# A change to a kernel

A Trainium2 kernel in Tile. Each change is traced through the code before it is run; then its result is given, and at the end why.

## The inputs

From the reference program:

~~~python
kernel_name = 'mk_conv_seq_d4_conv_nchw128_e1eb27'
~~~

The reference program's inputs, by name, type and shape:

~~~text
x: float32 [4, 128, 64, 64]
L0_conv_q_w: float32 [128, 128]
L0_conv_q_b: float32 [128]
L0_conv_v_w: float32 [128, 128]
L0_conv_v_b: float32 [128]
L0_conv_lw1_w: float32 [32, 128]
L0_conv_lw1_b: float32 [32]
L0_conv_lw2_w: float32 [1, 32]
L0_conv_lw2_b: float32 [1]
L0_conv_bw1_w: float32 [32, 128]
L0_conv_bw1_b: float32 [32]
L0_conv_bw2_w: float32 [1, 32]
L0_conv_bw2_b: float32 [1]
L0_conv_lin_w: float32 [128, 128, 3, 3]
L0_conv_lin_b: float32 [128]
L1_conv_W_in: float32 [128, 256]
L1_conv_K_conv: float32 [128, 1, 3, 3]
L1_conv_b_conv: float32 [128]
L1_conv_gamma: float32 [128]
L1_conv_beta: float32 [128]
L1_conv_W_dt: float32 [128, 136]
L1_conv_b_dt: float32 [136]
L1_conv_W_dtr: float32 [8, 128]
L1_conv_b_dtr: float32 [128]
L1_conv_A_log: float32 [128, 64]
L1_conv_D_param: float32 [128]
L1_conv_W_out: float32 [128, 128]
L2_conv_Wf: float32 [1, 128]
L2_conv_bf: float32 [1]
L2_conv_Wg: float32 [1, 128]
L2_conv_bg: float32 [1]
L2_conv_Wh: float32 [128, 128]
L2_conv_bh: float32 [128]
L3_conv_Win: float32 [512, 128]
L3_conv_conv_w: float32 [256, 1, 4]
L3_conv_conv_b: float32 [256]
L3_conv_Wx: float32 [40, 256]
L3_conv_Wdt: float32 [256, 8]
L3_conv_bdt: float32 [256]
L3_conv_A_log: float32 [256, 16]
L3_conv_D: float32 [256]
L3_conv_Wout: float32 [128, 256]
L3_conv_gn_w: float32 [128]
L3_conv_gn_b: float32 [128]
~~~

## The kernel

This version passes the check below. Parts that the changes do not touch are left out, as marked.

~~~python
from contextlib import ExitStack
import concourse.bass as bass
import concourse.tile as tile
from concourse import mybir
# ... lines 5 to 11 stand in the diff
PSUM = bass.MemoryType.PSUM
DRAM = bass.MemoryType.DRAM
P = 128
IMG = 64
L = IMG * IMG
PADW = IMG + 2
NB = 512
# ... lines 19 to 22 left out
class Queue:
    def __init__(self):
        self.run, self.runs = [], []
    def __len__(self):
        return len(self.run) + sum(len(r) for r in self.runs)
    def add(self, *runs):
        self.runs += [list(r) for r in runs]
    def first(self, *runs):
        self.runs[:0] = [list(r) for r in runs]
    def step(self):
        if not self.run:
            self.run = self.runs.pop(0)
        self.run.pop(0)()
    def steps(self, left):
        for _ in range(-(-len(self) // left)):
            self.step()
# ... lines 39 to 46 left out
class Net:
    def __init__(self, ctx, tc, ins, out):
        self.tc, self.nc, self.ins, self.out = tc, tc.nc, ins, out
        self.B = ins["x"].shape[0]
        self.const = ctx.enter_context(tc.tile_pool(name="const", bufs=1))
        dram = ctx.enter_context(tc.tile_pool(name="dram", bufs=1, space=DRAM))
        self.x3 = dram.tile([P, self.B * L], F32, name="x3", tag="x3")
        self.T = 1024
        self.c1 = dram.tile([ins["A_log"].shape[1], L], F32, name="c1", tag="c1")
        self.c3 = dram.tile([ins["A_log3"].shape[2], 2, self.T], F32, name="c3", tag="c3")
        self.x1 = dram.tile([P, L], F32, name="x1", tag="x1")
        self.norms = dram.tile([1, L], F32, name="norms", tag="norms")
        self.y3 = dram.tile([P, self.B * L], F32, name="y3", tag="y3")
        self.shared()
    def pool(self, name, bufs, psum=False):
        if psum:
            return self.tc.tile_pool(name=name, bufs=bufs, space=PSUM)
        return self.tc.tile_pool(name=name, bufs=bufs)
    def load(self, pool, name, src, shape=None):
# ... lines 66 to 81 left out
    def row_sum(self, pool, src, n, tag):
        part = pool.tile([P, n // IMG], F32, name=f"{tag}p", tag=f"{tag}p")
# ... lines 84 to 125 left out
    def shared(self):
        nc, const = self.nc, self.const
        self.ident = const.tile([P, P], F32, name="ident", tag="ident")
        make_identity(nc, self.ident)
# ... lines 130 to 135 left out
    def weights012(self, pool):
# ... lines 137 to 144 left out
        M = self.ins["lw1_wT"].shape[1]
        self.w1_T = pool.tile([P, 2 * M], F32, name="w1_T", tag="w1_T")
        self.w1_b = pool.tile([2 * M, 1], F32, name="w1_b", tag="w1_b")
        self.w2 = pool.tile([2 * M, 2], F32, name="w2", tag="w2")
        nc.vector.memset(self.w2, 0.0)
        for i, n in enumerate(("lw", "bw")):
            r = slice(i * M, (i + 1) * M)
            nc.sync.dma_start(out=self.w1_T[:, r], in_=self.ins[f"{n}1_wT"])
            nc.sync.dma_start(out=self.w1_b[r, :], in_=self.ins[f"{n}1_b"])
            nc.sync.dma_start(out=self.w2[r, i : i + 1], in_=self.ins[f"{n}2_wT"])
# ... lines 155 to 158 left out
        self.quarter = pool.tile([P, 1], F32, name="quarter", tag="quarter")
        nc.vector.memset(self.quarter, 1.0 / 32)
        self.A1 = self.neg_exp(pool, "A1", self.A_log, [P, self.A_log.shape[1]])
# ... lines 162 to 172 stand in the diff
        self.b_cd = pool.tile([NS + R, 1], F32, name="b_cd", tag="b_cd")
        nc.sync.dma_start(out=self.b_cd[0:NS, :], in_=self.ins["b_dt_bc"][NS : 2 * NS, :])
        nc.sync.dma_start(out=self.b_cd[NS:, :], in_=self.ins["b_dt_r"])
        self.W_dtr2 = pool.tile([P, P], F32, name="W_dtr2", tag="W_dtr2")
        nc.sync.dma_start(out=self.W_dtr2[NS : NS + R, :], in_=self.ins["W_dtr"])
        self.diagD1 = self.diagonals(pool, "diagD1", self.D_param, 1)[:, 0, :]
        self.W_inc = pool.tile([P, P], F32, name="W_inc", tag="W_inc")
        mean = pool.tile([P, 1], F32, name="W_mean", tag="W_mean")
# ... lines 181 to 188 stand in the diff
        NT = L // P
        U = NT // 2
        S = NCH * U
        LAG = U + 2
        with self.pool("l0", 1) as big, self.pool("l0t", 2) as tmp, self.pool("l0a", LAG + 3) as ap, \
# ... lines 194 to 198 left out
            def misc(name, rows=P):
                return ps1.tile([rows, NB], F32, name=name, tag="misc")
            def row(name, bufs=2, rows=P):
                return tmp.tile([rows, NB], F32, name=name, tag=name, bufs=bufs)
            def pair():
                return ps2.tile([P, 2, NB], F32, name="lg", tag="lg")
            for c in range(NCH):
                s = bass.ts(c, NB)
                xq = row("xq")
                nc.sync.dma_start(out=xq, in_=self.ins["x"][b, :, s])
# ... lines 209 to 211 left out
                nc.scalar.activation(q, ps[:, 0, :], AF.Identity, bias=self.q_b)
                sq = row("y")
                nc.gpsimd.tensor_tensor(sq, q, q, ALU.mult)
                nc.tensor.matmul(ps[:, 1, :], self.ones, sq, start=True, stop=True)
                own = row("own")
                nc.scalar.activation(own, ps[:, 1, :], AF.Sqrt)
                nc.sync.dma_start(out=self.norms[:, s], in_=own[0:1, :])
                inv = row("z")
                nc.vector.tensor_scalar(inv, own, 1e-4, None, ALU.max)
# ... lines 221 to 223 left out
                ps = misc("v_ps").rearrange("p (a b) -> p a b", b=P)
                for i in range(4):
                    nc.tensor.matmul(ps[:, i, :], xq[:, bass.ts(i, P)], self.v_wT, start=True, stop=True)
                nc.vector.tensor_tensor(
                    vT[:, 4 * c : 4 * c + 4, :], ps,
                    self.v_b.unsqueeze(1).to_broadcast([P, 4, P]), ALU.add,
# ... lines 230 to 235 left out
            queue = Queue()
# ... lines 237 to 246 left out
                    def go():
                        held["ps"] = misc("th_ps", rows)
                        pe.matmul(held["ps"], lhsT, held[key], start=True, stop=True)
# ... lines 250 to 268 left out
                    dve.tensor_tensor(bound[c], held["own"], ncut[c], ALU.add)
                    dve.scalar_tensor_tensor(bound[c], bound[c], 0.0, held["own"], ALU.max, ALU.mult)
# ... lines 271 to 320 left out
                def a():
                    held["z"] = row("z", 2)
                    act.copy(held["z"], zs.pop(c))
# ... lines 324 to 352 left out
            def convolved(c):
                s = bass.ts(c, NB)
                def taps(kh):
                    def go():
                        if kh == 0:
                            held["cv"] = misc("conv_ps")
                            held["res"] = row("xq")
                            sp.dma_start(out=held["res"], in_=self.ins["x"][b, :, s])
                        self.conv_row(pe, held["cv"], self.lin_wT, ypad, c, kh)
                    return go
# ... lines 363 to 365 left out
                def add():
                    dve.scalar_tensor_tensor(held["y"], held["y"], 0.2, held["y"], ALU.mult, ALU.max)
                    dve.tensor_tensor(held["y"], held["y"], held["res"], ALU.add)
                    sp.dma_start(out=self.x1[:, s], in_=held["y"])
# ... lines 370 to 376 left out
            for i in range(S + LAG + 2):
# ... lines 378 to 388 left out
                if i in due:
                    d = due.pop(i)
                    image(d)
                    if d:
                        queue.add(convolved(d - 1))
                    if d == NCH - 1:
                        queue.add(convolved(d))
# ... lines 396 to 399 left out
                if 0 < i <= S:
# ... lines 401 to 403 left out
                    if i % U == 0:
# ... lines 405 to 407 left out
                        queue.first(held_run)
                if i < S and m == 1 and c + 1 < NCH:
                    queue.add(thresholds(c + 1))
                if queue:
                    queue.steps(max(U - 4 - m, 1) if m < U - 3 else 1)
            queue.steps(1)
    def scan_stream(self, pools, blocks, side):
        pe, dve, act, pool, sp = self.pinned()
        rows, tmp, psd, pst = pools
        G = 2
        items = [(k, n) for k in range(len(blocks)) for n in range(blocks[k].NS)]
        W = self.T
        db, da, p, h, crow, total = {}, {}, {}, {}, {}, {}
        def spread(i):
            if i >= len(items):
# ... lines 423 to 432 stand in the diff
            k, n = items[i]
            B = blocks[k]
            da[i] = tmp.tile([P, W], F32, name="da", tag="da")
            act.activation(da[i], B.delta, AF.Exp, scale=B.decay[:, n : n + 1])
        def load(i):
# ... lines 438 to 440 left out
            t = rows.tile([P, G, W], F32, name="crow", tag="crow")
            from_ = blocks[k].c_rows[n : n + G, :]
            sp.dma_start(out=t, in_=from_.unsqueeze(0).to_broadcast([P, G, W]))
            for g in range(G):
                crow[i + g] = t[:, g, :]
        def summed(i):
            k, n = items[i]
            B = blocks[k]
            if n == 0:
                total[k] = pst.tile([P, W], F32, name="total", tag="total")
                for j in range(W // NB):
                    s = bass.ts(j, NB)
                    pe.matmul(total[k][:, s], B.diag_d, B.u[:, s], start=True, stop=False)
            for j in range(W // NB):
                s = bass.ts(j, NB)
                pe.matmul(total[k][:, s], self.ident, p[i][:, s], start=False, stop=(n == B.NS - 1))
            del p[i]
        def carried(i):
            k, n = items[i]
            B = blocks[k]
            act.copy(B.carry[:, n : n + 1], h[i][:, B.at : B.at + 1])
# ... lines 462 to 467 left out
        for i, (k, n) in enumerate(items):
            B = blocks[k]
            spread(i + 1)
            decayed(i + 2)
            dve.tensor_tensor(db[i], B.du, db[i], ALU.mult)
            if n == 1 and k:
                blocks[k - 1].done(total.pop(k - 1))
            h[i] = tmp.tile([P, W], F32, name="h", tag="h")
            dve.tensor_tensor_scan(
                h[i][:, B.way], da[i][:, B.way], db[i][:, B.way], B.carry[:, n : n + 1], ALU.mult, ALU.add,
            )
            del da[i], db[i]
            p[i] = tmp.tile([P, W], F32, name="p", tag="p")
# ... lines 481 to 487 left out
        summed(len(items) - 1)
        carried(len(items) - 1)
        blocks[-1].done(total.pop(len(blocks) - 1))
# ... lines 491 to 512 stand in the diff
        x = pool.tile([P, L], F32, name=f"x_{b}", tag="x")
        for c in range(NCH):
            s = bass.ts(c, NB)
            self.nc.sync.dma_start(out=x[:, s], in_=self.x1[:, s])
        return x
    def layer1(self, x):
        nc = self.nc
        NS = self.A_log.shape[1]
        W = self.T
        R = self.W_dtr.shape[0]
        pe, dve, act, pool, sp = self.pinned()
# ... lines 524 to 530 stand in the diff
            dve.memset(carry, 0.0)
            diag1 = self.diagonals(big, "diag1", self.K_conv, 9)
            xc = big.tile([P, L], F32, name="xc", tag="xc")
            cpad = self.padded_image(big, "cpad")
            self.exp_tables(act)
# ... lines 536 to 542 stand in the diff
                B.way, B.at = slice(None), W - 1
                B.c_rows = self.c1[:, bass.ts(w, W)]
                held = {}
                def begin():
# ... lines 547 to 553 stand in the diff
                    def a(c):
                        def go():
                            held["ps"] = misc("u0_ps")
                            pe.matmul(held["ps"], self.W_inc, x[:, o(c)], start=True, stop=True)
                        return go
                    def b(c):
                        def go():
                            s = bass.ts(c, NB)
                            if c == 0:
                                held["sq"] = scratch("sq")
                            act.copy(B.u[:, s], held["ps"])
                            act.activation(held["sq"][:, s], held["ps"], AF.Square)
                        return go
                    def d(half):
                        def go():
                            if half == 0:
                                held["var"] = misc("var_ps")
                            for t in range(half * N // 2, (half + 1) * N // 2):
                                pe.matmul(
                                    held["var"][:, t : t + 1], held["sq"][:, bass.ts(t, P)], self.mean_c[:, 0:1],
                                    start=True, stop=True,
                                )
                        return go
                    def e():
                        held["rs"] = tmp.tile([P, N], F32, name="rs", tag="rs")
                        act.activation(held["rs"], held["var"][:, 0:N], AF.Sqrt, bias=self.eps)
# ... lines 580 to 582 left out
                    def g(c):
                        def go():
                            held["rs", c] = misc("rs_ps")
                            for t in range(NB // P):
                                m = c * NB // P + t
                                pe.matmul(
                                    held["rs", c][:, bass.ts(t, P)], held["rs"][:, m : m + 1].to_broadcast([P, P]),
                                    self.ident, start=True, stop=True,
                                )
                        return go
                    def h():
                        for c in range(C):
                            s = bass.ts(c, NB)
                            dve.tensor_tensor(B.u[:, s], B.u[:, s], held["rs", c], ALU.mult)
                        dve.tensor_scalar(B.u, B.u, self.gamma, self.beta, ALU.mult, ALU.add)
                    steps = []
# ... lines 599 to 646 stand in the diff
                    queue.first(
                        [lambda c=c: finish_a(w * C + c) for c in range(C)] + [lambda c=c: finish_b(w * C + c) for c in range(C)]
                    )
                B.done = done
                return B, runs
            outs = {}
            def finish_a(c):
                outs[c] = misc("o_ps")
# ... lines 655 to 658 left out
            def image(c):
                def a():
                    outs["x"] = misc("xc_ps")
                    pe.matmul(outs["x"], self.W_in[:, P : 2 * P], x[:, bass.ts(c, NB)], start=True, stop=True)
                def b():
                    act.copy(
                        cpad[:, 1 + c * ROWS : 1 + (c + 1) * ROWS, 1 : 1 + IMG],
                        outs["x"].rearrange("p (a b) -> p a b", b=IMG),
                    )
                return [a, b]
            def depthwise(cs):
                steps = []
                def taps(c, kh):
                    def go():
                        if kh == 0:
                            outs["dw", c] = misc("dw_ps")
                        self.conv_row(pe, outs["dw", c], diag1, cpad, c, kh)
                    return go
                for c in cs:
                    steps += [taps(c, kh) for kh in range(3)]
                def silu():
                    for c in cs:
                        act.activation(xc[:, bass.ts(c, NB)], outs["dw", c], AF.Silu, bias=self.b_conv)
                    self.exp_tables(act)
# ... lines 683 to 686 left out
                return steps + [silu, times]
            blocks, runs = [], []
            for w in range(NW):
# ... lines 690 to 698 stand in the diff
                        queue.add(*[image(c) for c in range(NCH)])
# ... lines 700 to 706 stand in the diff
    def layer2(self, b, x):
        nc = self.nc
        NT = L // P
        with self.pool("l2", 1) as big, self.pool("l2t", 2) as tmp, self.pool("l2e", 3) as ep:
# ... lines 711 to 716 left out
            with self.pool("l2p", 4, True) as ps4:
                for c in range(NCH):
                    s = bass.ts(c, NB)
                    ps = ps4.tile([P, NB], F32, name="g_ps", tag="misc")
                    nc.tensor.matmul(ps, self.wg_rep, x[:, s], start=True, stop=True)
                    nc.scalar.activation(g[:, s], ps, AF.Identity, bias=self.bg)
                    nc.vector.tensor_reduce(gx[:, 0, c : c + 1], g[:, s], AX.X, ALU.max)
                    nc.vector.tensor_reduce(gx[:, 1, c : c + 1], g[:, s], AX.X, ALU.min)
                for t in range(NT):
                    ps = ps4.tile([P, NB], F32, name="h_ps", tag="misc")
# ... lines 727 to 734 left out
            with self.pool("l2a", 1, True) as ps1:
                accs = [ps1.tile([P, NB], F32, name=f"acc{c}", tag=f"acc{c}") for c in range(NCH)]
                for t in range(NT):
                    e = ep.tile([P, L], F32, name="e", tag="e")
                    z = tmp.tile([P, 1], F32, name="z", tag="z")
                    nc.scalar.activation(
                        e, g, AF.Exp, bias=ntop[:, t : t + 1], scale=fcol[:, t : t + 1], accum_out=z,
# ... lines 742 to 746 left out
                for c in range(NCH):
                    s = bass.ts(c, NB)
                    o = tmp.tile([P, NB], F32, name="o", tag="o")
                    nc.vector.tensor_tensor(o, accs[c], x[:, s], ALU.add)
                    nc.sync.dma_start(out=self.x3[:, b * L + c * NB : b * L + (c + 1) * NB], in_=o)
    def weights3(self, pool):
        nc = self.nc
        self.load_all(pool, [
            "WinT", "conv_b", "WdtT", "bdt", "A_log3", "D3", "WoutT", "gn_w", "gn_b",
        ])
        self.J = self.A_log3.shape[1]
        self.NS3 = self.A_log3.shape[2]
        self.K3 = self.ins["conv_w"].shape[0]
        J, NS = self.J, self.NS3
        R = self.WdtT.shape[0]
        E = J * P
        self.A3 = self.neg_exp(pool, "A3", self.A_log3, [P, J, NS])
        self.Wk = pool.tile([P, self.K3, E], F32, name="Wk", tag="Wk")
        for i in range(self.K3):
            nc.sync.dma_start(out=self.Wk[:, i, :], in_=self.ins["conv_w"][i : i + 1, :].to_broadcast([P, E]))
# ... lines 767 to 779 stand in the diff
        nc.vector.memset(self.group, 0.0)
        for g in range(P // G):
            nc.vector.memset(self.group[g * G : (g + 1) * G, g * G : (g + 1) * G], 1.0 / (G * L))
    def layer3(self):
        nc = self.nc
        T, N = self.T, self.B * L
# ... lines 786 to 792 stand in the diff
            J, NS, H = self.J, self.NS3, self.K3 - 1
            R = self.WdtT.shape[0]
            E = J * P
            NT = N // T
            recon = big.tile([P, L], F32, name="recon", tag="recon")
            carries = {}
            for forward in (True, False):
# ... lines 800 to 806 stand in the diff
                return scr.tile([P, T], F32, name=name, tag="s")
            class Chunk:
                pass
            def fetch(K):
                lo = K.ch * T
                K.xt = work.tile([P, T + H], F32, name="xt", tag="xt")
                first, end = (lo - H, lo + T) if K.forward else (lo, lo + T + H)
                a, z = max(first, 0), min(end, N)
                if a > first:
                    dve.memset(K.xt[:, 0 : a - first], 0.0)
# ... lines 817 to 822 stand in the diff
                def begin():
                    K.u = work.tile([P, J, T], F32, name="u", tag="u")
# ... lines 825 to 853 stand in the diff
                                act.activation(K.u[:, j, s], held["u", c], AF.Silu, bias=self.conv_b[:, j : j + 1])
                            else:
# ... lines 856 to 926 stand in the diff
                        for c in range(C):
                            act.copy(t[:, bass.ts(c, NB)], held[c])
                        sp.dma_start(out=self.y3[:, lo : lo + T], in_=t)
                    else:
                        at = lo % L
# ... lines 932 to 938 stand in the diff
            def finish(b):
                M = L // T
                held = {}
                def small(name, n=1):
                    return tmp.tile([P, n], F32, name=name, tag=name, bufs=1)
                def sums(m):
                    def go():
                        if m == 0:
                            held["sum"] = small("sum", M)
                        act.activation(scratch("junk"), recon[:, bass.ts(m, T)], AF.Identity, accum_out=held["sum"][:, m : m + 1])
                    return go
                def over_group(key):
                    def go():
                        t = small("one")
                        dve.tensor_reduce(t, held[key], AX.X, ALU.add)
                        held["ps"] = misc("group_ps")
                        pe.matmul(held["ps"][:, 0:1], self.group, t, start=True, stop=True)
# ... lines 956 to 959 left out
                def squares(m):
                    def go():
                        if m == 0:
                            held["dev"] = small("dev", M)
                        act.activation(scratch("junk"), recon[:, bass.ts(m, T)], AF.Square, bias=held["nmean"], accum_out=held["dev"][:, m : m + 1])
                    return go
                def scale():
                    held["scale"] = small("scale")
                    act.activation(held["scale"], held["ps"][:, 0:1], AF.Sqrt, bias=self.eps)
# ... lines 969 to 974 left out
                def silus(m):
                    def go():
                        held["res", m] = scratch("res")
                        sp.dma_start(out=held["res", m], in_=self.x3[:, b * L + m * T : b * L + (m + 1) * T])
                        r = recon[:, bass.ts(m, T)]
                        act.activation(r, r, AF.Silu, bias=held["shift"], scale=held["scale"])
                        if m % 2:
                            self.exp_tables(act)
                    return go
                def outs(m):
                    def go():
                        r = recon[:, bass.ts(m, T)]
                        pool.tensor_tensor(r, r, held["res", m], ALU.add)
                        sp.dma_start(out=self.out[b, :, bass.ts(m, T)], in_=r)
                    return go
                runs = [[sums(m) for m in range(M)] + [over_group("sum"), mean]]
                runs += [[squares(m) for m in range(M)] + [over_group("dev"), scale, shift]]
                for m in range(0, M, 2):
                    def two(f, m=m):
                        def go():
                            f(m)()
                            f(m + 1)()
                        return go
                    runs.append([two(silus), two(outs)])
                return runs
            chunks = []
            for forward in (True, False):
                for ch in range(NT) if forward else reversed(range(NT)):
                    K = Chunk()
                    K.ch, K.forward, K.turn = ch, forward, len(chunks) % 2
                    K.blocks = []
                    for j in range(J):
                        B = Block()
                        B.NS, B.sel, B.decay, B.carry = NS, self.sel3, self.A3[:, j, :], carries[forward][:, j, :]
                        B.diag_d = self.diagD3[:, j, :]
                        B.way, B.at = (slice(None), T - 1) if forward else (slice(None, None, -1), 0)
                        B.c_rows = self.c3[:, K.turn, :]
                        def done(total, K=K, j=j):
                            dve.tensor_tensor(K.sz[:, j, :], K.sz[:, j, :], total, ALU.mult)
                            if j == J - 1:
                                queue.first(*post(K))
                        B.done = done
                        K.blocks.append(B)
# ... lines 1018 to 1029 stand in the diff
def conv_seq_kernel(ctx: ExitStack, tc: tile.TileContext, ins, out: bass.AP):
    net = Net(ctx, tc, ins, out)
    with net.pool("w012", 1) as pool:
# ... lines 1033 to 1040 left out
def layouts(i):
# ... lines 1042 to 1044 left out
    tiles = lambda v: v.reshape(-1, 128, *v.shape[1:]).swapaxes(0, 1)
    B, C = i["x"].shape[:2]
    r = i["L1_conv_W_dtr"].shape[0]
    out = {
        "x": i["x"].reshape(B, C, -1),
# ... lines 1050 to 1061 left out
        "lin_wT": i["L0_conv_lin_w"].transpose(1, 2, 3, 0).reshape(C, 9, C),
        "lin_b": col(i["L0_conv_lin_b"]),
        "W_in": i["L1_conv_W_in"],
        "K_conv": i["L1_conv_K_conv"].reshape(C, 9),
# ... lines 1066 to 1068 left out
        "W_dt": i["L1_conv_W_dt"],
# ... lines 1070 to 1084 left out
        "WxT": tiles(i["L3_conv_Wx"].T),
        "WdtT": i["L3_conv_Wdt"].T,
        "bdt": tiles(i["L3_conv_bdt"]),
# ... lines 1088 to 1094 left out
def kernel(**inputs):
# ... lines 1096 to 1101 left out
    shape = inputs["x"].shape
# ... lines 1103 to 1113 left out
~~~

## The check

Each version is built for the chip and then run in the instruction-level simulator with its race detector on. The run must end, and the outputs must be finite and agree with the reference within bounds. A version can fail by a data race, a semaphore race, a deadlock, NaN or inf, wrong values, a read of memory that it has not written, or a refusal by the build. The simulator fills memory that was never written with NaN and refuses most reads of bytes that still belong to an earlier tile. Tile gives a tile its slot at its first write; tiles of one tag take their slots in the order in which the code first writes them, while other ready work may be reordered; a deadlock over slots is found when the kernel is built. The race detector takes semaphore waits and drains, with what follows from them, as order. Queue order serves between TensorE's matmuls and transposes, except in the row-tile case below; on another engine it does not order a compute instruction's write after an earlier compute instruction's read, whatever the distance. It also counts as data races, when nothing orders them, two engines on one PSUM bank and 32-partition quadrant, reads included; two matmuls from different row tiles of one tiling mode into one bank and quadrant; and two Pool instructions in which different Q7 cores both read or both write the same 16 partitions, the cores being counted from each operand's start partition. A wait on an engine's compute instruction covers its earlier compute instructions. Most reads of SBUF or PSUM bytes last written under another tensor's name are refused, padding included.

## Change 1, to the kernel above

~~~diff
--- before.py
+++ after.py
@@ -5,7 +5,7 @@
 from concourse.masks import make_identity
 from concourse._compat import with_exitstack
 F32 = mybir.dt.float32
-F32R = mybir.dt.float32r
+BF16 = mybir.dt.bfloat16
 AF = mybir.ActivationFunctionType
 ALU = mybir.AluOpType
 AX = mybir.AxisListType
@@ -162,11 +162,15 @@
         self.wg_rep = self.replicated(pool, "wg_rep", self.WgT)
         NS = self.A_log.shape[1]
         R = self.W_dtr.shape[0]
-        self.W_bb = pool.tile([P, 2, NS], F32, name="W_bb", tag="W_bb")
-        self.b_bb = pool.tile([P, 1], F32, name="b_bb", tag="b_bb")
-        for i in range(2):
-            nc.sync.dma_start(out=self.W_bb[:, i, :], in_=self.ins["W_dt"][:, R : R + NS])
-            nc.sync.dma_start(out=self.b_bb[i * NS : (i + 1) * NS, :], in_=self.ins["b_dt_bc"][0:NS, :])
+        self.W_bb = pool.tile([P, 2, P], F32, name="W_bb", tag="W_bb")
+        self.b_bb = pool.tile([P, 2], F32, name="b_bb", tag="b_bb")
+        nc.vector.memset(self.W_bb, 0.0)
+        nc.vector.memset(self.b_bb, 0.0)
+        for g in range(2):
+            n = slice(g * NS // 2, (g + 1) * NS // 2)
+            for at in self.PARTS:
+                nc.sync.dma_start(out=self.W_bb[:, g, at : at + NS // 2], in_=self.ins["W_dt"][:, R + n.start : R + n.stop])
+                nc.sync.dma_start(out=self.b_bb[at : at + NS // 2, g : g + 1], in_=self.ins["b_dt_bc"][n, :])
         self.W_cd = pool.tile([P, NS + R], F32, name="W_cd", tag="W_cd")
         nc.sync.dma_start(out=self.W_cd[:, 0:NS], in_=self.ins["W_dt"][:, R + NS : R + 2 * NS])
         nc.sync.dma_start(out=self.W_cd[:, NS:], in_=self.ins["W_dt"][:, 0:R])
@@ -181,8 +185,24 @@
         nc.vector.tensor_reduce(mean, self.W_in[:, 0:P], AX.X, ALU.add)
         nc.vector.tensor_scalar(mean, mean, 1.0 / P, None, ALU.mult)
         nc.vector.tensor_scalar(self.W_inc, self.W_in[:, 0:P], mean, None, ALU.subtract)
-        self.sel1 = pool.tile([P, NS], F32R, name="sel1", tag="sel1")
-        nc.vector.tensor_tensor(self.sel1, self.ident[:, 0:NS], self.ident[:, NS : 2 * NS], ALU.add)
+        self.sel1 = self.selectors(pool, "sel1", NS // 2)
+    PARTS = (0, 64, 96)
+    def selectors(self, pool, name, n):
+        a, b, c = self.PARTS
+        t = pool.tile([P, n], F32, name=f"{name}f", tag=f"{name}f")
+        self.nc.vector.tensor_tensor(t, self.ident[:, a : a + n], self.ident[:, b : b + n], ALU.add)
+        self.nc.vector.tensor_tensor(t, t, self.ident[:, c : c + n], ALU.add)
+        sel = pool.tile([P, n], BF16, name=name, tag=name)
+        self.nc.vector.tensor_copy(sel, t)
+        return sel
+    def in_parts(self, act, pool, parts, full):
+        return [
+            lambda: act.copy(parts, full),
+            lambda: pool.tensor_tensor(full[64:], full[64:], parts[64:], ALU.subtract),
+            lambda: act.copy(parts[64:], full[64:]),
+            lambda: pool.tensor_tensor(full[96:], full[96:], parts[96:], ALU.subtract),
+            lambda: act.copy(parts[96:], full[96:]),
+        ]
     def layer0(self, b):
         nc = self.nc
         pe, dve, act, pool, sp = self.pinned()
@@ -423,10 +443,14 @@
                 return
             k, n = items[i]
             B = blocks[k]
+            M = B.sel.shape[1]
             db[i] = psd.tile([P, W], F32, name="db", tag="db")
             for j in range(W // NB):
                 s = bass.ts(j, NB)
-                pe.matmul(db[i][:, s], B.sel[:, n : n + 1].to_broadcast([P, P]), B.parts[:, s], start=True, stop=True)
+                pe.matmul(
+                    db[i][:, s], B.sel[:, n % M : n % M + 1].to_broadcast([P, P]), B.parts[:, n // M, s],
+                    start=True, stop=True,
+                )
         def decayed(i):
             if i >= len(items):
                 return
@@ -491,22 +515,18 @@
     def pinned(self):
         nc = self.nc
         return [InOrder(self.tc, e) for e in (nc.tensor, nc.vector, nc.scalar, nc.gpsimd, nc.sync)]
-    def softplus_wide(self, scratch, out, e, W):
+    def softplus_steps(self, out, e, w, d):
         pe, dve, act, pool, sp = self.pinned()
-        w = scratch("sp_w")
-        d = scratch("sp_d")
         def logs():
             act.activation(e, e, AF.Exp, scale=-1.0)
             act.activation(w, e, AF.Ln, bias=1.0)
-        def rests():
-            dve.tensor_scalar(d, e, 1.0, 1.0, ALU.add, ALU.subtract)
-        def add1():
-            pool.tensor_tensor(d, e, d, ALU.subtract)
-        def add2():
-            dve.tensor_tensor(w, w, d, ALU.add)
-        def add3():
-            pool.tensor_tensor(out, out, w, ALU.add)
-        return [logs, rests, add1, add2, add3]
+        return [
+            logs,
+            lambda: dve.tensor_scalar(d, e, 1.0, 1.0, ALU.add, ALU.subtract),
+            lambda: pool.tensor_tensor(d, e, d, ALU.subtract),
+            lambda: pool.tensor_tensor(out, out, w, ALU.add),
+            lambda: pool.tensor_tensor(out, out, d, ALU.add),
+        ]
     def exp_tables(self, act):
         act.preload_act_table_set("natural_log_exp_and_others")
     def fetched(self, pool, b):
@@ -524,7 +544,7 @@
         C = W // NB
         NW = L // W
         with self.pool("l1", 1) as big, self.pool("l1c", 2) as work, self.pool("l1t", 2) as tmp, \
-                self.pool("l1s", 4) as scr, self.pool("l1u", 3) as st, self.pool("l1v", 2) as rows, \
+                self.pool("l1s", 1) as scr, self.pool("l1u", 3) as st, self.pool("l1v", 2) as rows, \
                 self.pool("l1p", 2, True) as ps1, self.pool("l1q", 2, True) as psd, \
                 self.pool("l1z", 1, True) as pst:
             carry = big.tile([P, NS], F32, name="carry", tag="carry")
@@ -536,7 +556,7 @@
             def misc(name, rows=P):
                 return ps1.tile([rows, NB], F32, name=name, tag="misc")
             def scratch(name):
-                return scr.tile([P, W], F32, name=name, tag="s")
+                return scr.tile([P, W], F32, name=name, tag=name)
             def prepared(w):
                 B = Block()
                 B.NS, B.sel, B.decay, B.carry, B.diag_d = NS, self.sel1, self.A1, carry, self.diagD1
@@ -547,7 +567,7 @@
                     B.u = work.tile([P, W], F32, name="u", tag="u")
                     B.delta = work.tile([P, W], F32, name="delta", tag="delta")
                     B.du = work.tile([P, W], F32, name="du", tag="du")
-                    B.parts = work.tile([P, W], F32R, name="parts", tag="parts")
+                    B.parts = work.tile([P, 2, W], BF16, name="parts", tag="parts")
                 def norm():
                     N = W // P
                     o = lambda c: slice(w * W + c * NB, w * W + (c + 1) * NB)
@@ -599,48 +619,44 @@
                     for c in range(C):
                         steps += [a(c), b(c)]
                     return steps + [d(0), d(1), e, f] + [g(c) for c in range(C)] + [h]
-                def rows_of(c):
+                def rows_of(g):
+                    def a():
+                        held["full"] = scratch("sq")
+                        for c in range(C):
+                            held["b", c] = misc("b_ps")
+                            pe.matmul(held["b", c], self.W_bb[:, g, :], B.u[:, bass.ts(c, NB)], start=True, stop=True)
+                    def b():
+                        for c in range(C):
+                            act.activation(
+                                held["full"][:, bass.ts(c, NB)], held["b", c], AF.Identity, bias=self.b_bb[:, g : g + 1],
+                            )
+                        aside.add(self.in_parts(act, pool, B.parts[:, g, :], held["full"]))
+                    return [a, b]
+                def steps_of(c):
                     o = slice(w * W + c * NB, w * W + (c + 1) * NB)
                     s = bass.ts(c, NB)
                     def a():
-                        held["b"] = misc("b_ps")
-                        pe.matmul(held["b"], self.W_bb.rearrange("p a b -> p (a b)"), B.u[:, s], start=True, stop=True)
                         held["c"] = misc("c_ps", NS + R)
                         pe.matmul(held["c"], self.W_cd, B.u[:, s], start=True, stop=True)
                     def b():
-                        t = tmp.tile([P, NB], F32, name="b", tag="b")
-                        act.activation(t, held["b"], AF.Identity, bias=self.b_bb)
-                        held["b"] = t
                         t = tmp.tile([NS + R, NB], F32, name="cd", tag="cd")
                         act.activation(t, held["c"], AF.Identity, bias=self.b_cd)
                         held["c"] = t
                         sp.dma_start(out=self.c1[:, o], in_=t[0:NS])
                     def d():
-                        dve.tensor_copy(B.parts[:, s], held["b"])
-                        dve.tensor_tensor(B.parts[NS:, s], held["b"][NS:], B.parts[NS:, s].bitcast(F32), ALU.subtract)
                         held["de"] = misc("de_ps")
                         pe.matmul(held["de"], self.W_dtr2[NS : NS + R, :], held["c"][NS : NS + R], start=True, stop=True)
                     def e():
                         if c == 0:
-                            held["e"] = scratch("sp_e")
+                            held["e"] = scratch("e")
                         act.activation(B.delta[:, s], held["de"], AF.Relu, bias=self.b_dtr)
                         act.activation(held["e"][:, s], held["de"], AF.Abs, bias=self.b_dtr)
+                        if c == C - 1:
+                            aside.add(self.softplus_steps(B.delta, held["e"], B.du, scratch("d")) + [last])
                     return [a, b, d, e]
-                def soft():
-                    return self.softplus_wide(scratch, B.delta, held["e"], W)
                 def last():
                     pool.tensor_tensor(B.du, B.delta, B.u, ALU.mult)
-                runs = [[begin] + norm()]
-                for c in range(C):
-                    runs.append(rows_of(c))
-                lazy = []
-                def part(m):
-                    def go():
-                        if not lazy:
-                            lazy.extend(soft())
-                        lazy[m]()
-                    return go
-                runs.append([part(m) for m in range(5)] + [last])
+                runs = [[begin] + norm()] + [steps_of(c) for c in range(C)] + [rows_of(g) for g in range(2)]
                 def done(total):
                     s = bass.ts(w, W)
                     dve.tensor_tensor(xc[:, s], xc[:, s], total, ALU.add)
@@ -690,9 +706,12 @@
                 B, todo = prepared(w)
                 blocks.append(B)
                 runs.append(todo)
-            queue = Queue()
+            queue, aside = Queue(), Queue()
             queue.add(*runs[0])
-            queue.steps(1)
+            while queue or aside:
+                for q in (queue, aside):
+                    if q:
+                        q.step()
             def side(k, n):
                 if n == 0:
                     if k == 0:
@@ -700,7 +719,9 @@
                     if k + 1 < NW:
                         queue.add(*runs[k + 1])
                     queue.add(depthwise(range(k * C, (k + 1) * C)))
-                queue.steps(max(NS - 8 - n, 1))
+                queue.steps(max(NS - 20 - n, 1))
+                if aside:
+                    aside.steps(max(NS - 5 - n, 1) if n > NS - 18 else len(aside))
             self.scan_stream((rows, st, psd, pst), blocks, side)
             queue.steps(1)
         return x
@@ -767,13 +788,13 @@
             nc.vector.tensor_tensor(self.Wk[:, i, :], self.Wk[:, i, :], self.WinT[:, 0:E], ALU.mult)
         self.Wbcd = pool.tile([P, J, P], F32, name="Wbcd", tag="Wbcd")
         nc.vector.memset(self.Wbcd, 0.0)
-        for i in range(2):
-            nc.sync.dma_start(out=self.Wbcd[:, :, 2 * NS * i : 2 * NS * (i + 1)], in_=self.ins["WxT"][:, :, R : R + 2 * NS])
-        nc.sync.dma_start(out=self.Wbcd[:, :, 64 : 64 + R], in_=self.ins["WxT"][:, :, 0:R])
+        for at in self.PARTS:
+            nc.sync.dma_start(out=self.Wbcd[:, :, at : at + NS], in_=self.ins["WxT"][:, :, R : R + NS])
+        nc.sync.dma_start(out=self.Wbcd[:, :, NS : 2 * NS], in_=self.ins["WxT"][:, :, R + NS : R + 2 * NS])
+        nc.sync.dma_start(out=self.Wbcd[:, :, 32 : 32 + R], in_=self.ins["WxT"][:, :, 0:R])
         self.Wdt2 = pool.tile([P, E], F32, name="Wdt2", tag="Wdt2")
-        nc.sync.dma_start(out=self.Wdt2[64 : 64 + R, :], in_=self.ins["WdtT"])
-        self.sel3 = pool.tile([P, NS], F32R, name="sel3", tag="sel3")
-        nc.vector.tensor_tensor(self.sel3, self.ident[:, 0:NS], self.ident[:, 2 * NS : 3 * NS], ALU.add)
+        nc.sync.dma_start(out=self.Wdt2[32 : 32 + R, :], in_=self.ins["WdtT"])
+        self.sel3 = self.selectors(pool, "sel3", NS)
         self.diagD3 = self.diagonals(pool, "diagD3", self.D3, J)
         G = 32
         self.group = pool.tile([P, P], F32, name="group", tag="group")
@@ -786,7 +807,7 @@
         C = T // NB
         pe, dve, act, pool, sp = self.pinned()
         with self.pool("l3w", 1) as big, self.pool("l3", 2) as work, self.pool("l3t", 2) as tmp, \
-                self.pool("l3x", 4) as scr, self.pool("l3u", 3) as st, self.pool("l3r", 2) as rows, \
+                self.pool("l3x", 2) as scr, self.pool("l3u", 3) as st, self.pool("l3r", 2) as rows, \
                 self.pool("l3p", 2, True) as ps1, self.pool("l3q", 2, True) as psd, \
                 self.pool("l3s", 1, True) as pst:
             self.weights3(big)
@@ -800,7 +821,7 @@
                 carries[forward] = big.tile([P, J, NS], F32, name=f"carry{int(forward)}", tag=f"carry{int(forward)}")
                 nc.vector.memset(carries[forward], 0.0)
             self.exp_tables(act)
-            queue = Queue()
+            queue, aside = Queue(), Queue()
             def misc(name, rows=P):
                 return ps1.tile([rows, NB], F32, name=name, tag="misc")
             def scratch(name):
@@ -817,6 +838,9 @@
                 if z < end:
                     dve.memset(K.xt[:, z - first : T + H], 0.0)
                 sp.dma_start(out=K.xt[:, a - first : z - first], in_=self.x3[:, a:z])
+                if not K.forward:
+                    K.yf = work.tile([P, T], F32, name="yf", tag="yf")
+                    sp.dma_start(out=K.yf, in_=self.y3[:, lo : lo + T])
             def prep(K, after):
                 own = H if K.forward else 0
                 held = {}
@@ -825,29 +849,32 @@
                     K.sz = work.tile([P, J, T], F32, name="sz", tag="sz")
                     K.delta = work.tile([P, J, T], F32, name="delta", tag="delta")
                     K.du = work.tile([P, J, T], F32, name="du", tag="du")
-                    K.parts = work.tile([P, T], F32R, name="parts", tag="parts")
+                    K.parts = work.tile([P, 1, T], BF16, name="parts", tag="parts")
                     for j in range(J):
                         B = K.blocks[j]
                         B.u, B.delta, B.du, B.parts = K.u[:, j, :], K.delta[:, j, :], K.du[:, j, :], K.parts
-                def taps(j, c):
-                    def go():
-                        held["u", c] = misc("u_ps")
-                        for i in range(self.K3):
+                def taps(j, c, half):
+                    def go():
+                        if half == 0:
+                            held["u", c] = misc("u_ps")
+                        for i in range(half * self.K3 // 2, (half + 1) * self.K3 // 2):
                             o = c * NB + (i if K.forward else H - i)
                             pe.matmul(
                                 held["u", c], self.Wk[:, i, bass.ts(j, P)], K.xt[:, o : o + NB],
                                 start=(i == 0), stop=(i == self.K3 - 1),
                             )
                     return go
-                def gate(j):
-                    def go():
-                        for c in range(C):
-                            o = own + c * NB
-                            held["z", c] = misc("z_ps")
-                            pe.matmul(held["z", c], self.WinT[:, E + j * P : E + (j + 1) * P], K.xt[:, o : o + NB], start=True, stop=True)
+                def gate(j, c):
+                    def go():
+                        o = own + c * NB
+                        held["z", c] = misc("z_ps")
+                        pe.matmul(held["z", c], self.WinT[:, E + j * P : E + (j + 1) * P], K.xt[:, o : o + NB], start=True, stop=True)
                     return go
                 def silu(j, key):
                     def go():
+                        if key == "z":
+                            while K.soft[j]:
+                                aside.step()
                         for c in range(C):
                             s = bass.ts(c, NB)
                             if key == "u":
@@ -856,71 +883,65 @@
                                 act.activation(K.sz[:, j, s], held["z", c], AF.Silu)
                         self.exp_tables(act)
                     return go
-                def rows_a():
-                    for c in range(C):
-                        s = bass.ts(c, NB)
+                def rows_a(c):
+                    def go():
                         held["b", c] = misc("bc_ps")
                         for j in range(J):
-                            pe.matmul(held["b", c], self.Wbcd[:, j, :], K.u[:, j, s], start=(j == 0), stop=(j == J - 1))
+                            pe.matmul(held["b", c], self.Wbcd[:, j, :], K.u[:, j, bass.ts(c, NB)], start=(j == 0), stop=(j == J - 1))
+                    return go
                 def rows_b():
+                    K.bc = tmp.tile([P, T], F32, name="bc", tag="bc", bufs=1)
                     for c in range(C):
-                        t = tmp.tile([P, NB], F32, name="bc", tag="bc")
-                        act.copy(t, held["b", c])
-                        held["b", c] = t
-                        sp.dma_start(out=self.c3[:, K.turn, bass.ts(c, NB)], in_=t[NS : 2 * NS])
-                def rows_c():
-                    for c in range(C):
-                        s = bass.ts(c, NB)
-                        t = held["b", c]
-                        dve.tensor_copy(K.parts[:, s], t)
-                        dve.tensor_tensor(K.parts[32:64, s], t[32:64], K.parts[32:64, s].bitcast(F32), ALU.subtract)
+                        act.copy(K.bc[:, bass.ts(c, NB)], held["b", c])
+                    sp.dma_start(out=self.c3[:, K.turn, :], in_=K.bc[NS : 2 * NS])
                 def step_a(j):
                     def go():
                         for c in range(C):
                             held["de", c] = misc("de_ps")
-                            pe.matmul(held["de", c], self.Wdt2[64 : 64 + R, bass.ts(j, P)], held["b", c][64 : 64 + R], start=True, stop=True)
+                            pe.matmul(
+                                held["de", c], self.Wdt2[32 : 32 + R, bass.ts(j, P)], K.bc[32 : 32 + R, bass.ts(c, NB)],
+                                start=True, stop=True,
+                            )
                     return go
                 def step_b(j):
                     def go():
-                        held["e", j] = scratch("sp_e")
+                        e = scratch("e")
                         for c in range(C):
                             s = bass.ts(c, NB)
                             act.activation(K.delta[:, j, s], held["de", c], AF.Relu, bias=self.bdt[:, j : j + 1])
-                            act.activation(held["e", j][:, s], held["de", c], AF.Abs, bias=self.bdt[:, j : j + 1])
-                    return go
-                def soft(j, m):
-                    def go():
-                        if m == 0:
-                            held["sp", j] = self.softplus_wide(scratch, K.delta[:, j, :], held["e", j], T)
-                        held["sp", j][m]()
+                            act.activation(e[:, s], held["de", c], AF.Abs, bias=self.bdt[:, j : j + 1])
+                        aside.add(
+                            self.softplus_steps(K.delta[:, j, :], e, K.du[:, j, :], K.sz[:, j, :]) + [last(j)]
+                        )
+                        if j == J - 1:
+                            aside.add(self.in_parts(act, pool, K.parts[:, 0, :], K.bc))
                     return go
                 def last(j):
                     def go():
                         pool.tensor_tensor(K.du[:, j, :], K.delta[:, j, :], K.u[:, j, :], ALU.mult)
-                    return go
+                        K.soft[j] = False
+                    return go
+                K.soft = [True] * J
                 runs = [[begin]]
                 for j in range(J):
-                    runs.append([taps(j, c) for c in range(C)] + [silu(j, "u")])
-                runs.append([rows_a, rows_b, rows_c])
+                    runs.append([taps(j, c, half) for c in range(C) for half in range(2)] + [silu(j, "u")])
+                runs.append([rows_a(c) for c in range(C)] + [rows_b])
                 for j in range(J):
-                    runs.append([step_a(j), step_b(j)] + [soft(j, m) for m in range(5)] + [last(j)])
-                for j in range(J):
-                    runs.append([gate(j), silu(j, "z")])
+                    runs.append([step_a(j), step_b(j)])
                 if after:
                     runs.append([lambda: fetch(after)])
+                for j in range(J):
+                    runs.append([gate(j, c) for c in range(C)] + [silu(j, "z")])
                 return runs
             def post(K):
                 lo = K.ch * T
                 held = {}
-                def start():
-                    if not K.forward:
-                        K.yf = tmp.tile([P, T], F32, name="yf", tag="yf", bufs=1)
-                        sp.dma_start(out=K.yf, in_=self.y3[:, lo : lo + T])
-                def a():
-                    for c in range(C):
+                def a(c):
+                    def go():
                         held[c] = misc("o_ps")
                         for j in range(J):
                             pe.matmul(held[c], self.WoutT[:, j, :], K.sz[:, j, bass.ts(c, NB)], start=(j == 0), stop=(j == J - 1))
+                    return go
                 def b():
                     if K.forward:
                         t = scratch("yo")
@@ -932,7 +953,7 @@
                         for c in range(C):
                             s = slice(at + c * NB, at + (c + 1) * NB)
                             dve.tensor_tensor(recon[:, s], held[c], K.yf[:, bass.ts(c, NB)], ALU.add)
-                runs = [[start, a, b]]
+                runs = [[a(c) for c in range(C)] + [b]]
                 if not K.forward and lo % L == 0:
                     runs += finish(lo // L)
                 return runs
@@ -1018,12 +1039,17 @@
                     chunks.append(K)
             fetch(chunks[0])
             queue.add(*prep(chunks[0], chunks[1]))
-            queue.steps(1)
+            while queue or aside:
+                for q in (queue, aside):
+                    if q:
+                        q.step()
             def side(k, n):
                 K, j = k // J, k % J
                 if j == 0 and n == 1 and K + 1 < len(chunks):
                     queue.add(*prep(chunks[K + 1], chunks[K + 2] if K + 2 < len(chunks) else None))
                 queue.steps(max((J - j) * NS - 6 - n, 1))
+                if aside:
+                    aside.steps(1 if (J - j) * NS - 5 - n <= 0 else max(len(aside), 1))
             self.scan_stream((rows, st, psd, pst), [B for K in chunks for B in K.blocks], side)
             queue.steps(1)
 @with_exitstack
~~~

### Trace

1. The hunks, in order.
- Constants: `F32R` goes, `BF16` comes.
- `weights012`: `W_bb` becomes [P, 2, P] and `b_bb` [P, 2], zeroed, then filled at `PARTS` = (0, 64, 96).
- `selectors` builds a bf16 `sel`. `in_parts` splits `full` into three bf16 parts on ScalarE and Pool.
- `spread`: indexes `sel` by `n % M` and `parts` by `n // M`.
- `softplus_steps`: the caller passes `w` and `d`. The last two adds run on Pool.
- Layer 1: `l1s` has bufs 1 with tags `sq`, `e`, `d`. New `rows_of(g)`, `steps_of(c)`, queue `aside` and pacing.
- `weights3`: new `Wbcd` columns, `Wdt2` at rows 32.
- Layer 3: `l3x` has bufs 2, `yf` moves into `fetch`, `bc` is [P, T] with bufs 1, `gate` runs last, new pacing.

2. Sizes. The old `W_bb` was [P, 2, NS] with a [P, 1] bias, so layer 1 has NS = 64, C = 2, M = 32. In layer 3 the old `t[32:64]` began at 2·NS, so NS = 16. J is not printed. The pacing is run for J = 2, which is 32 `side` calls per chunk.

3. Layer 1 weights. For each g, columns 0:32, 64:96 and 96:128 hold the same 32 B columns. Columns 32:64 and bias rows 32:64 stay zero from the memsets. `sel1` column n has ones at partitions n, 64+n and 96+n, exact in bf16. For n = 40, `spread` takes column 8 of `parts[:, 1]`, which is B row 32+8, as wanted.

4. `in_parts` values. With hi = bf16(x), rows 64: become x − hi and `parts[64:]` = mid. Rows 96: then become x − hi − mid and `parts[96:]` = lo. The selector sums hi + mid + lo. The first `act.copy(parts, full)` writes all 128 rows, so the broadcast matmul meets no unwritten row.

5. Operands and Pool races. All Pool operands are in SBUF. `full[64:]`, `parts[64:]` start together, as do the `[96:]` slices. Counting cores from the start partition, `full[64:]` puts partitions 96–111 on core 2 and `full[96:]` puts them on core 0. Are the two unordered? `act.copy(parts[64:], full[64:])` waits on the first subtract, and the second reads that copy's `parts[96:]`, so they are chained. The next Pool use of those bytes follows `act.copy(parts[96:], full[96:])` and a new ScalarE write. Whether the builder accepts an fp32 minus bf16 `tensor_tensor` on Pool, the Trainium skill does not say.

6. Layer 1 prologue. The queue holds begin + norm (12 steps), 4 + 4 `steps_of`, and 2 + 2 `rows_of`. At t = 20, `e` adds six softplus steps, run at t = 20–25. At t = 21 `rows_of(0).a` makes tile A of tag `sq`. At t = 22 it is written and `in_parts(0)` queues behind softplus. At t = 23 tile B is made, and at t = 24 `act.activation(held["full"]...)` writes B.

7. Is B's slot free? Tag `sq` has one slot. A's readers are `in_parts(0)`, issued from t = 26, and the first is `act.copy(parts, full)` on ScalarE. B's first write is on ScalarE at t = 24, before that copy in code order, and it needs A released. A's release needs that copy. `act` is an `InOrder` wrapper from the same `pinned()` call in `layer1`. If it holds issue order, B's write waits for A's release, which waits for a copy queued behind B's write. That is a cycle.

8. The timing is checked again against `Queue.step`. `add` appends runs, and `step` pops a new run only when `self.run` is empty. The lines for `f` are left out, but it is one list entry: begin, a0, b0, a1, b1, d0, d1, e, f, g0, g1, h make 12. In the loop `for q in (queue, aside)` the aside steps once in the same trip as `e` at t = 20: logs. Then come t = 21 `tensor_scalar`, 22 subtract, 23 add, 24 add (after B's write in that trip) and 25 `last`. `in_parts(0)` starts at t = 26. Steps 6 and 7 stand.

9. Could a reorder break the cycle? The body of `InOrder` is left out (lines 39 to 46). The printed lines show only the names `pinned` and `InOrder(self.tc, e)`, one wrapper per engine, with every ScalarE instruction of `layer1` issued through `act`. Tile reorders ready work that carries no edge, so an unpinned copy could pass the blocked write. A wrapper that chains each instruction to its predecessor removes that freedom. The captured `held["full"]` is right in either case: `in_parts` takes the tile as an argument, so its lambdas keep A.

10. Layer 1 steady state. For k = 1 the queue holds 24 + 8 steps plus the `first` run of 4, about 36 over `left` = 44 − n, so one step per call. `done` is issued at n = 1 and its run goes ahead: step 1 starts the norm run at n = 0, which finishes at n = 11, then the finish run at n = 12–15. `e` falls at n = 23, A's write at n = 25 and B's write at n = 27. `aside.steps(len(aside))` does one step per call, so softplus takes n = 23–28 and `in_parts(0)` begins at n = 29. B's write again comes before A's readers, the same pattern as the prologue.

11. Layer 1 softplus. `w` = `B.du` is written by Ln, read by the add, then overwritten by `last`. `d` and `e` have one tile per block, with readers issued within six steps. The sum out + w + d matches the old one.

12. Layer 3, briefly. `Wbcd` holds B at 0:16, 64:80 and 96:112, C at 16:32, and dt at 32:32+R, matching `K.bc[NS : 2 * NS]` and `Wdt2[32 : 32 + R]`. `K.sz[:, j]` serves as `d`, and `while K.soft[j]: aside.step()` drains it before Silu overwrites it. `yf` for the first backward chunk (NT − 1) is fetched in prep of the last forward chunk. That comes before `post` of that same forward chunk writes `self.y3[:, lo : lo + T]` for ch = NT − 1. The fetch then reads unwritten `y3`. Before the change, `start` in `post` read it after that write. This fault lies in layer 3 at run time.

13. Weighing. The slot cycle on `sq` forms in the first block of layer 1 and would be found at build, ahead of anything simulated. It rests on `act` keeping issue order, which the printed name and use indicate but whose body is left out. If the build does get through, the early `yf` read of `y3` in step 12 is certain on every schedule and would show as an unwritten read or NaN. The forecast is a deadlock found at build.

Verdict before the run: it deadlocks (chance of passing: 3 in 100).

### Result

The version deadlocked.

~~~text
DeadlockException: Deadlock detected!
Tile sq_2975 (needed by I-2981, InstActivation from kernel.py::45) is waiting for a slot of tag 'sq' (without tag= or offset=, a tile's tag is its name) of pool 'l1s' (bufs=1); all of that tag's slots are held by sq_2966.
Tile crow_3029 (needed by I-3030, InstDMACopy from kernel.py::45) is waiting for a slot of tag 'crow' (without tag= or offset=, a tile's tag is its name) of pool 'l1v' (bufs=2); all of that tag's slots are held by crow_3002, crow_3004.
If the tiles on a line above must be live at the same time, raise bufs= for their tag or give some of them another tag.
  line 1136, in kernel: with _tile.TileContext(nc) as tc:
~~~

## Trying a fix

Step 7 holds: sq_2975 is B, sq_2966 is A, and B's write I-2981 waits on the one slot of 'sq' in 'l1s'. The repair must give B a second slot. Step 12's early `yf` read needs its load back behind the `y3` write, in `post`.

~~~diff
--- before.py
+++ after.py
@@ -557,5 +557,5 @@
                 return ps1.tile([rows, NB], F32, name=name, tag="misc")
             def scratch(name):
-                return scr.tile([P, W], F32, name=name, tag=name)
+                return scr.tile([P, W], F32, name=name, tag=name, bufs=2 if name == "sq" else 1)
             def prepared(w):
                 B = Block()
@@ -839,7 +839,4 @@
                     dve.memset(K.xt[:, z - first : T + H], 0.0)
                 sp.dma_start(out=K.xt[:, a - first : z - first], in_=self.x3[:, a:z])
-                if not K.forward:
-                    K.yf = work.tile([P, T], F32, name="yf", tag="yf")
-                    sp.dma_start(out=K.yf, in_=self.y3[:, lo : lo + T])
             def prep(K, after):
                 own = H if K.forward else 0
@@ -937,4 +934,8 @@
                 lo = K.ch * T
                 held = {}
+                def start():
+                    if not K.forward:
+                        K.yf = tmp.tile([P, T], F32, name="yf", tag="yf", bufs=1)
+                        sp.dma_start(out=K.yf, in_=self.y3[:, lo : lo + T])
                 def a(c):
                     def go():
@@ -954,5 +955,5 @@
                             s = slice(at + c * NB, at + (c + 1) * NB)
                             dve.tensor_tensor(recon[:, s], held[c], K.yf[:, bass.ts(c, NB)], ALU.add)
-                runs = [[a(c) for c in range(C)] + [b]]
+                runs = [[start] + [a(c) for c in range(C)] + [b]]
                 if not K.forward and lo % L == 0:
                     runs += finish(lo // L)
~~~

Norm's `sq` is released on TensorE before B, so A and B fit two slots, and both are drained before the next block's norm. `l1s` returns to 16 KiB per partition, its size before the change, while tag `b` is gone, so space should hold. Each `yf` load now follows the forward `post` that wrote its columns. What remains open is the Pool subtract of mixed dtypes and the layer 3 pacing, which depends on J. Chance of passing: 80 in 100.

The patched version passed the check.

The run confirms that the patched version builds and passes. It was not run on a chip. The patch cures the slot cycle and puts the `y3` read after its write, though no run tested either hunk alone. It gives up the early load of `yf` and spends one more slot on `sq`. The cause's "must give B a second slot" is too strong: draining `aside` before B's write would also free the slot.

## Why change 1 failed

Tile frees a slot only after the holder's readers finish. A new tile's first write must therefore not stand, on an engine that keeps issue order, ahead of a reader of the tile whose slot it takes, or ahead of anything that such a reader waits for. With one slot, that tile is the one before. Here the readers were deferred to `aside` and the write was not.

The norm's `held["sq"] = scratch("sq")` also stood in the passing kernel, where it took tag `s` with four slots, and no split was deferred to a second queue.

The second fault, which step 12 traces, was never run alone. Its rule is that a load placed before the store of the same bytes in program order cannot receive the stored values; Tile orders the store after the load. Before the change, `start` stood in `post`, behind the forward `post` of the same columns.

On a chip. The build stops while the instructions are being ordered, so no program exists and nothing reaches a chip.

The trace in hindsight. One clause of step 9 is false: not every ScalarE instruction of `layer1` goes through its `act`, since `softplus_steps` and `scan_stream` each call `self.pinned()` for wrappers of their own. The blocked write and the copy do share `layer1`'s `act`, so the cycle stands. In step 3, column 8 is a column of `sel`; it picks partitions 8, 72 and 104 of `parts[:, 1]`. Steps 6 to 8 decided the case, and their counts hold.

Steps 7, 9 and 13 rested on the left-out body of `InOrder`. The deadlock shows that the copy was not moved ahead of the blocked write. Step 10 rested on the left-out call of `side`, and J = 2 in step 2 was a guess.

Step 5's doubt is settled for the builder: the patched version keeps the fp32 minus bf16 subtract on Pool. Step 12's fault was not run, and the patched version removes it.

To carry over. When a change lowers a tag's slots or defers a tile's readers, find the tile whose slot each new tile must take. Check that no reader of it, and nothing that such a reader waits for, is issued behind the new tile's first write on an engine that keeps issue order.
